# A change to a kernel

A Trainium2 kernel in Tile for eight cores. Each change is traced through the code before it is run; then its result is given, and at the end why.

## The inputs

From the reference program:

~~~python
kernel_name = 'mk_perceiver_d1_seqx_r4_1cd5a0'
~~~

The reference program's inputs, by name, type and shape, before any split over the cores:

~~~text
x: bfloat16 [4, 64, 256]
ctx_512: bfloat16 [4, 1024, 128]
L0_xattn_Wq: bfloat16 [256, 1024]
L0_xattn_Wk: bfloat16 [128, 1024]
L0_xattn_Wv: bfloat16 [128, 1024]
L0_xattn_Wo: bfloat16 [1024, 256]
L0_xattn_bo: bfloat16 [256]
L0_attn_k: bfloat16 [2048, 256]
L0_attn_v: bfloat16 [2048, 256]
L0_ffn_router_w: bfloat16 [8, 256]
L0_ffn_w1: bfloat16 [8, 256, 1024]
L0_ffn_b1: bfloat16 [8, 1024]
L0_ffn_w2: bfloat16 [8, 1024, 256]
L0_ffn_b2: bfloat16 [8, 256]
~~~

## The kernel

This version passes the check below.

~~~python
from concourse import mybir
import concourse.bass as bass
from concourse.masks import make_identity
BF = mybir.dt.bfloat16
F32 = mybir.dt.float32
AF = mybir.ActivationFunctionType
ALU = mybir.AluOpType
AX = mybir.AxisListType
ET = mybir.EngineType
C8 = ("core_a", "core_b", "hbm")
GROUP = [list(range(8))]
DEN_MIN, DEN_MAX = 1e-20, 1e20
def input_shard_spec():
    return {
        "x": (("core_a", "core_b"), "hbm", None),
        "ctx_512": (("core_a", "core_b"), None, None),
        "L0_attn_k": (C8, None),
        "L0_ffn_w1": (C8, None, None),
        "L0_ffn_b1": (C8, None),
        "L0_ffn_w2": (C8, None, None),
        "L0_ffn_b2": (C8, None),
    }
def kernel(tc, ins, outs):
    nc = tc.nc
    out = outs[0]
    with tc.sbuf_pool(name="sb", bufs=1) as sb, \
         tc.sbuf_pool(name="wk2", bufs=2) as wk, \
         tc.tile_pool(name="psM", bufs=3, space=bass.MemoryType.PSUM) as psM, \
         tc.tile_pool(name="psX", bufs=1, space=bass.MemoryType.PSUM) as psX, \
         tc.manual_schedule(engines={ET.PE, ET.DVE, ET.Activation, ET.Pool}):
        psS_cm = tc.tile_pool(name="psS", bufs=2, space=bass.MemoryType.PSUM)
        psS = psS_cm.__enter__()
        def pm(shape, dt=F32):
            return psM.tile(shape, dt, tag="m", name="m")
        def gather(dst, src, **kw):
            with tc.collective(replica_groups=GROUP, shared_outs=[dst], sems=1) as cc:
                (r,) = cc.sems
                inc = cc.remote_dma_broadcast_einops(dst, src, remote_sem=r, **kw)
                cc.wait_inc(r, inc, acquire=[dst])
        nc.scalar.preload_act_table_set("natural_log_exp_and_others")
        x_sb = sb.tile([32, 256], BF, name="x_sb")
        nc.sync.dma_start(out=x_sb[:], in_=ins["x"][0])
        wk0 = sb.tile([128, 256], BF, name="wk0")
        nc.gpsimd.dma_start(out=wk0[:], in_=ins["L0_xattn_Wk"][:, 0:256])
        wqv = ins["L0_xattn_Wq"][:, :].rearrange("(a p) c -> p a c", p=128)
        wq0 = sb.tile([128, 2, 256], BF, name="wq0")
        nc.sync.dma_start(out=wq0[:], in_=wqv[:, :, 0:256])
        ctx = sb.tile([128, 8, 128], BF, name="ctx")
        nc.sync.dma_start(out=ctx[:], in_=ins["ctx_512"][0].rearrange("(p a) c -> p a c", p=128))
        wkr = sb.tile([128, 768], BF, name="wkr")
        nc.gpsimd.dma_start(out=wkr[:], in_=ins["L0_xattn_Wk"][:, 256:1024])
        wqr = sb.tile([128, 2, 768], BF, name="wqr")
        nc.sync.dma_start(out=wqr[:], in_=wqv[:, :, 256:1024])
        ksh = sb.tile([128, 2, 256], BF, name="ksh")
        nc.sync.dma_start(out=ksh[:], in_=ins["L0_attn_k"][:, :].rearrange("(p a) c -> p a c", p=128))
        wv = sb.tile([128, 1024], BF, name="wv")
        nc.sync.dma_start(out=wv[:], in_=ins["L0_xattn_Wv"][:, :])
        wo = sb.tile([128, 8, 256], BF, name="wo")
        nc.sync.dma_start(out=wo[:], in_=ins["L0_xattn_Wo"][:, :].rearrange("(a p) c -> p a c", p=128))
        vv = ins["L0_attn_v"][:, :].rearrange("(r p a) c -> p r a c", p=128, a=2)
        vsb = [sb.tile([128, 4, 2, 256], BF, name="vsb%d" % h) for h in range(2)]
        nc.sync.dma_start(out=vsb[0][:], in_=vv[:, 0:4])
        onesb = sb.tile([128, 256], BF, name="onesb")
        nc.vector.memset(onesb[:], 1.0)
        eps = sb.tile([128, 1], F32, name="eps")
        nc.vector.memset(eps[:], 1e-5)
        idb = sb.tile([128, 128], BF, name="idb")
        make_identity(nc, idb[:])
        idf = sb.tile([128, 128], F32, name="idf")
        nc.gpsimd.tensor_copy(idf[:], idb[:])
        qbd = sb.tile([128, 8, 2, 32], BF, name="qbd")
        nc.vector.memset(qbd[:], 0.0)
        meanb = sb.tile([128, 128], BF, name="meanb")
        nc.vector.memset(meanb[:], 1.0 / 256)
        mhalf = sb.tile([32, 1], F32, name="mhalf")
        nc.vector.memset(mhalf[:], -0.5)
        ctx1 = sb.tile([128, 8, 130], BF, name="ctx1")
        nc.vector.memset(ctx1[:, :, 128:130], 1.0)
        hello = sb.tile([1, 8], BF, name="hello")
        nc.vector.memset(hello[:], 0.0)
        hello_all = sb.tile([1, 8, 8], BF, name="hello_all")
        gather(hello_all[:], hello[:], repeat="R p f -> S p R f")
        bo = sb.tile([1, 256], BF, name="bo")
        nc.gpsimd.dma_start(out=bo[:], in_=ins["L0_xattn_bo"][:].unsqueeze(0))
        wr = sb.tile([8, 256], BF, name="wr")
        nc.gpsimd.dma_start(out=wr[:], in_=ins["L0_ffn_router_w"][:, :])
        nc.gpsimd.tensor_copy(ctx1[:, :, 0:128], ctx[:])
        b1 = sb.tile([1, 1024], BF, name="b1")
        nc.gpsimd.dma_start(out=b1[:], in_=ins["L0_ffn_b1"][:, :])
        b2 = sb.tile([1, 256], BF, name="b2")
        nc.gpsimd.dma_start(out=b2[:], in_=ins["L0_ffn_b2"][:, :])
        same = sb.tile([128, 128], F32, name="same")
        nc.gpsimd.memset(same[:], 0.0)
        for b in range(4):
            nc.gpsimd.memset(same[32 * b:32 * b + 32, 32 * b:32 * b + 32], 1.0)
        wcol_i = sb.tile([128, 64], mybir.dt.int32, name="wcol_i")
        nc.gpsimd.iota(wcol_i[:].rearrange("q (a r p) -> q a r p", a=2, r=2), [[16, 2], [32, 2], [1, 16]], base=0, channel_multiplier=0)
        wcol = sb.tile([128, 64], F32, name="wcol")
        nc.gpsimd.tensor_copy(wcol[:], wcol_i[:])
        zerob = sb.tile([128, 1], BF, name="zerob")
        nc.gpsimd.memset(zerob[:], 0.0)
        junk = psX.tile([128, 512], F32, name="junk")
        def warm(n, cols=128):
            for _ in range(n):
                nc.tensor.matmul(junk[:, 0:cols], lhsT=onesb[:, 0:128], rhs=onesb[:, 0:cols], start=True, stop=True)
        warm(20)
        st = sb.tile([32, 6], F32, name="st")
        nc.vector.bn_stats(st[:], x_sb[:])
        mv = sb.tile([32, 2], F32, name="mv")
        nc.vector.bn_aggr(mv[:], st[:])
        lv = sb.tile([32, 1], F32, name="lv")
        nc.scalar.activation(lv[:], mv[:, 1:2], AF.Ln, bias=eps[0:32], scale=1.0)
        rs = sb.tile([32, 1], F32, name="rs")
        nc.scalar.activation(rs[:], lv[:], AF.Exp, scale=-0.5)
        xn = sb.tile([32, 256], BF, name="xn")
        nc.vector.tensor_scalar(xn[:], x_sb[:], mv[:, 0:1], rs[:], op0=ALU.subtract, op1=ALU.mult)
        wkT = sb.tile([128, 8, 128], BF, name="wkT")
        qp = sb.tile([128, 512], BF, name="qp")
        xnT = sb.tile([128, 2, 32], BF, name="xnT")
        ctxT = sb.tile([128, 8, 128], BF, name="ctxT")
        def wk_transpose(ps, p0, p1):
            for p in range(p0, p1):
                src = wk0[:, p * 128:(p + 1) * 128] if p < 2 else wkr[:, (p - 2) * 128:(p - 1) * 128]
                nc.tensor.transpose(ps[:, p - p0, :], src, idb[:])
        def q_heads(p0, p1, fill=0):
            q_ps = pm([128, p1 - p0, 32])
            for p in range(p0, p1):
                for a in range(2):
                    w = wq0[:, a, p * 128:(p + 1) * 128] if p < 2 else wqr[:, a, (p - 2) * 128:(p - 1) * 128]
                    nc.tensor.matmul(q_ps[:, p - p0, :], lhsT=w, rhs=xnT[:, a, :], start=(a == 0), stop=(a == 1))
            nc.vector.tensor_scalar(qbd[0:64, p0:p1, 0, :], q_ps[0:64], 0.125, None, op0=ALU.mult)
            nc.vector.tensor_scalar(qbd[64:128, p0:p1, 1, :], q_ps[64:128], 0.125, None, op0=ALU.mult)
        def q_fold(p0, p1):
            qp_ps = pm([128, p1 - p0, 64])
            for p in range(p0, p1):
                nc.tensor.matmul(qp_ps[:, p - p0, :], lhsT=wkT[:, p, :], rhs=qbd[:, p].rearrange("k a t -> k (a t)"),
                                 start=True, stop=True)
            nc.vector.tensor_copy(qp[:, p0 * 64:p1 * 64], qp_ps[:].rearrange("k p t -> k (p t)"))
        wk_ps = pm([128, 2, 128], BF)
        wk_transpose(wk_ps, 0, 2)
        nc.scalar.copy(wkT[:, 0:2], wk_ps[:])
        warm(3)
        xnT_ps = pm([128, 2, 32], BF)
        for a in range(2):
            nc.tensor.transpose(xnT_ps[:, a, :], xn[:, a * 128:(a + 1) * 128], idb[0:32, 0:32])
        nc.vector.tensor_copy(xnT[:], xnT_ps[:])
        ct_ps = [psS.tile([128, 4, 128], BF, tag="s", name="ct") for _ in range(2)]
        for a in range(4):
            nc.tensor.transpose(ct_ps[0][:, a, :], ctx[:, a, :], idb[:])
        nc.scalar.copy(ctxT[:, 0:4], ct_ps[0][:])
        q_heads(0, 2)
        for a in range(4):
            nc.tensor.transpose(ct_ps[1][:, a, :], ctx[:, 4 + a, :], idb[:])
        nc.scalar.copy(ctxT[:, 4:8], ct_ps[1][:])
        q_fold(0, 2)
        wkr_ps = pm([128, 6, 128], BF)
        wk_transpose(wkr_ps, 2, 8)
        nc.scalar.copy(wkT[:, 2:8], wkr_ps[:])
        PTs = [None] * 4
        OT = sb.tile([128, 512], BF, name="OT")
        aT = sb.tile([128, 8, 32], BF, name="aT")
        os = [None] * 4
        den = sb.tile([128, 4], F32, name="den")
        rden = sb.tile([128, 4], F32, name="rden")
        def scores(i, cuts=(0, 8)):
            s_ps = psS.tile([128, 8, 128], F32, tag="s", name="s")
            for a in range(8):
                nc.tensor.matmul(s_ps[:, a, :], lhsT=ctxT[:, a, :], rhs=qp[:, i * 128:(i + 1) * 128], start=True, stop=True)
            PT = sb.tile([128, 8, 128], BF, name="PT%d" % i)
            for lo, hi in zip(cuts, cuts[1:]):
                nc.scalar.activation(PT[:, lo:hi].rearrange("k a m -> k (a m)"), s_ps[:, lo:hi].rearrange("k a m -> k (a m)"), AF.Exp)
            PTs[i] = PT
        def values(i, PT=None):
            PT = PT or PTs[i]
            o_ps = pm([128, 129])
            for a in range(8):
                nc.tensor.matmul(o_ps[:], lhsT=PT[:, a, :], rhs=ctx1[:, a, 0:129], start=(a == 0), stop=(a == 7))
            nc.vector.reciprocal(rden[:, i:i + 1], o_ps[:, 128:129])
            nc.vector.tensor_copy(den[:, i:i + 1], o_ps[:, 128:129])
            o = wk.tile([128, 128], BF, name="o")
            nc.vector.tensor_scalar(o[:], o_ps[:, 0:128], rden[:, i:i + 1], None, op0=ALU.mult)
            os[i] = o
        def heads_T(i):
            oT_ps = pm([128, 128], BF)
            nc.tensor.transpose(oT_ps[:], os[i][:], idb[:])
            nc.vector.tensor_copy(OT[:, i * 128:(i + 1) * 128], oT_ps[:])
        def heads(i):
            a_ps = pm([128, 2, 64])
            for p in range(2 * i, 2 * i + 2):
                nc.tensor.matmul(a_ps[:, p - 2 * i, :], lhsT=wv[:, p * 128:(p + 1) * 128], rhs=OT[:, p * 64:(p + 1) * 64],
                                 start=True, stop=True)
            nc.vector.tensor_copy(aT[0:64, 2 * i:2 * i + 2], a_ps[0:64, :, 0:32])
            nc.vector.tensor_copy(aT[64:128, 2 * i:2 * i + 2], a_ps[64:128, :, 32:64])
        scores(0)
        q_heads(2, 8)
        gp = sb.tile([128, 2, 256], BF, name="gp")
        for c in range(2):
            g_ps = pm([128, 256])
            for a in range(2):
                nc.tensor.matmul(g_ps[:], lhsT=ksh[:, a, c * 128:(c + 1) * 128], rhs=ksh[:, a, :], start=(a == 0), stop=(a == 1))
            if c == 0:
                q_fold(2, 4)
                scores(1)
            nc.vector.tensor_copy(gp[:, c, :], g_ps[:])
        q_fold(4, 8)
        kTs = sb.tile([128, 2, 2, 128], BF, name="kTs")
        kT = sb.tile([128, 8, 2, 2, 128], BF, name="kT")
        kt_ps = pm([128, 2, 2, 128], BF)
        for c in range(2):
            for a in range(2):
                nc.tensor.transpose(kt_ps[:, c, a, :], ksh[:, a, c * 128:(c + 1) * 128], idb[:])
        nc.vector.tensor_copy(kTs[:], kt_ps[:])
        gs = sb.tile([128, 64], BF, name="gs")
        gpv = gp[:].rearrange("p a (s f) -> p (a s) f", f=64)
        G = sb.tile([128, 2, 256], BF, name="G")
        Gv = G[:].rearrange("p a (s f) -> p (a s) f", f=64)
        kTv = kT[:].rearrange("p r c a n -> p r (c a n)")
        w1 = sb.tile([128, 2, 1024], BF, name="w1")
        w2 = sb.tile([128, 8, 256], BF, name="w2")
        with tc.collective(replica_groups=GROUP, shared_outs=[gs[:], kTv, Gv], shared_ins=[gpv], sems=3) as cc:
            rg, rk, ra = cc.sems
            inc_g = cc.remote_dma_broadcast_einops(gs[:], gpv, remote_sem=rg, reduce="R p S f -> S p f", op=ALU.add)
            inc_k = cc.remote_dma_broadcast_einops(kTv, kTs[:].rearrange("p c a n -> p (c a n)"), remote_sem=rk, repeat="R p f -> S p R f")
            cc.wait_inc(rg, inc_g, acquire=[gs[:]], acquire_for_writing=[gpv])
            inc_a = cc.remote_dma_broadcast_einops(Gv, gs[:], remote_sem=ra, repeat="R p f -> S p R f")
            for late in (vsb[1][0:1, 0, 0, 0:2], w1[0:1, 0, 0:2], w2[0:1, 0, 0:2]):
                nc.gpsimd.memset(late, 0.0)
            nc.sync.dma_start(out=vsb[1][:], in_=vv[:, 4:8])
            nc.sync.dma_start(out=w1[:], in_=ins["L0_ffn_w1"][0].rearrange("(a p) c -> p a c", p=128))
            nc.sync.dma_start(out=w2[:], in_=ins["L0_ffn_w2"][0].rearrange("(a p) c -> p a c", p=128))
            cc.wait_inc(rk, inc_k, acquire=[kTv])
            cc.wait_inc(ra, inc_a, acquire=[Gv])
        def proj_out(x1_ps, p0, p1, start=False):
            for p in range(p0, p1):
                for c in range(2):
                    nc.tensor.matmul(x1_ps[:, c, :], lhsT=wo[:, p, c * 128:(c + 1) * 128], rhs=aT[:, p, :],
                                     start=False, stop=(p == 7 and c == 1))
        def skip_in(x1_ps, start):
            for c in range(2):
                cs = slice(c * 128, (c + 1) * 128)
                nc.tensor.matmul(x1_ps[:, c, :], lhsT=x_sb[:, cs], rhs=idb[0:32, 0:32], start=(start and c == 0), stop=False)
                nc.tensor.matmul(x1_ps[:, c, :], lhsT=bo[:, cs], rhs=onesb[0:1, 0:32], start=False, stop=False)
        values(0)
        scores(2)
        heads_T(0)
        wrT_ps = pm([128, 2, 8], BF)
        for a in range(2):
            nc.tensor.transpose(wrT_ps[:, a, :], wr[:, a * 128:(a + 1) * 128], idb[0:8, 0:8])
        wrT = sb.tile([128, 2, 8], F32, name="wrT")
        nc.vector.tensor_copy(wrT[:], wrT_ps[:])
        heads(0)
        values(1)
        scores(3, (0, 4, 8))
        heads_T(1)
        warm(1)
        heads(1)
        x1_ps = psS.tile([128, 2, 32], F32, tag="s", name="x1_ps")
        values(2)
        skip_in(x1_ps[:], True)
        proj_out(x1_ps[:], 0, 4)
        heads_T(2)
        warm(2)
        heads(2)
        values(3)
        proj_out(x1_ps[:], 4, 6)
        warm(3)
        heads_T(3)
        warm(4)
        heads(3)
        warm(3)
        proj_out(x1_ps[:], 6, 8)
        nc.scalar.preload_act_table(AF.Gelu)
        psS_cm.__exit__(None, None, None)
        psH_cm = tc.tile_pool(name="psH", bufs=4, space=bass.MemoryType.PSUM)
        psH = psH_cm.__enter__()
        x1b = sb.tile([128, 2, 32], BF, name="x1b")
        x1T = sb.tile([128, 2, 32], F32, name="x1T")
        x1l = sb.tile([128, 2, 32], BF, name="x1l")
        xcT = sb.tile([128, 2, 32], BF, name="xcT")
        prod = sb.tile([128, 2, 32], BF, name="prod")
        n2 = sb.tile([32, 1], F32, name="n2")
        rn = sb.tile([32, 1], BF, name="rn")
        scn = sb.tile([128, 16, 32], F32, name="scn")
        scs = sb.tile([128, 16, 32], F32, name="scs")
        g2 = sb.tile([128, 16, 32], BF, name="g2")
        def stage2(x1_ps, x2_ps, main):
            fill = warm if main else (lambda n: None)
            nc.vector.tensor_copy(x1b[:], x1_ps[:])
            nc.vector.tensor_copy(x1T[:], x1_ps[:])
            fill(4)
            mu_ps = pm([128, 32])
            for a in range(2):
                nc.tensor.matmul(mu_ps[:], lhsT=meanb[:], rhs=x1b[:, a, :], start=(a == 0), stop=(a == 1))
            nc.vector.tensor_tensor(xcT[:], x1T[:], mu_ps[:].unsqueeze(1).to_broadcast([128, 2, 32]), op=ALU.subtract)
            fill(4)
            gx_ps = pm([128, 2, 32])
            for c in range(2):
                for a in range(2):
                    nc.tensor.matmul(gx_ps[:, c, :], lhsT=G[:, a, c * 128:(c + 1) * 128], rhs=xcT[:, a, :],
                                     start=(a == 0), stop=(a == 1))
            nc.vector.tensor_tensor(prod[:], gx_ps[:], xcT[:], op=ALU.mult)
            sc_ps = [psH.tile([128, 8, 32], F32, tag="h", name="sc") for _ in range(2)]
            def bank_scores(j0, j1):
                for j in range(j0, j1):
                    for a in range(2):
                        nc.tensor.matmul(sc_ps[j // 8][:, j % 8, :], lhsT=kT[:, j // 2, a, j % 2, :], rhs=xcT[:, a, :],
                                         start=(a == 0), stop=(a == 1))
            bank_scores(0, 8)
            n2_ps = pm([32, 1])
            for a in range(2):
                nc.tensor.matmul(n2_ps[:], lhsT=prod[:, a, :], rhs=onesb[:, 0:1], start=(a == 0), stop=(a == 1))
            nc.vector.tensor_scalar(n2[:], n2_ps[:], 1.0 / 2048, None, op0=ALU.mult)
            if main:
                nc.gpsimd.tensor_tensor(rn[:], n2[:], mhalf[:], op=ALU.pow)
            else:
                nc.scalar.activation(n2[:], n2[:], AF.Ln)
                nc.scalar.activation(rn[:], n2[:], AF.Exp, scale=-0.5)
            nc.scalar.copy(scs[:, 0:8], sc_ps[0][:])
            bank_scores(8, 16)
            nc.scalar.copy(scs[:, 8:16], sc_ps[1][:])
            nc.vector.tensor_tensor(x1l[:], x1T[:], x1b[:], op=ALU.subtract)
            for c in range(2):
                nc.tensor.matmul(x2_ps[:, c, :], lhsT=idb[:], rhs=x1b[:, c, :], start=(c == 0), stop=False)
                nc.tensor.matmul(x2_ps[:, c, :], lhsT=idb[:], rhs=x1l[:, c, :], start=False, stop=False)
            if main:
                flag_count()
            fill(1)
            rb_ps = pm([128, 32])
            nc.tensor.matmul(rb_ps[:], lhsT=rn[:].to_broadcast([32, 128]), rhs=idb[0:32, 0:32], start=True, stop=True)
            for h in range(2):
                hs = slice(8 * h, 8 * h + 8)
                nc.vector.tensor_tensor(scn[:, hs], scs[:, hs], rb_ps[:].unsqueeze(1).to_broadcast([128, 8, 32]), op=ALU.mult)
                nc.scalar.activation(g2[:, hs], scn[:, hs], AF.Gelu)
            if main:
                ffn1_bias(0)
                ffn1_bias(1)
            fill(7)
            nc.scalar.preload_act_table_set("natural_log_exp_and_others")
            for h in range(2):
                for j in range(8 * h, 8 * h + 8):
                    for c in range(2):
                        nc.tensor.matmul(x2_ps[:, c, :], lhsT=vsb[h][:, j // 2 - 4 * h, j % 2, c * 128:(c + 1) * 128], rhs=g2[:, j, :],
                                         start=False, stop=(j == 15 and c == 1))
        bad1 = sb.tile([128, 4], F32, name="bad1")
        bad2 = sb.tile([128, 4], F32, name="bad2")
        badc = sb.tile([128, 1], F32, name="badc")
        badb = sb.tile([128, 1], BF, name="badb")
        flag = sb.tile([1, 1], mybir.dt.int32, name="flag")
        def flag_count():
            nc.vector.tensor_scalar(bad1[:], den[:], DEN_MAX, None, op0=ALU.is_gt)
            nc.vector.scalar_tensor_tensor(bad2[:], den[:], DEN_MIN, bad1[:], op0=ALU.is_lt, op1=ALU.add, accum_out=badc[:])
            nc.vector.tensor_copy(badb[:], badc[:])
            fl_ps = pm([1, 1])
            nc.tensor.matmul(fl_ps[:], lhsT=badb[:], rhs=onesb[:, 0:1], start=True, stop=True)
            nc.vector.tensor_copy(flag[:], fl_ps[:])
        hT = sb.tile([128, 8, 256], BF, name="hT")
        h_ps = [None] * 4
        def ffn1_bias(q):
            h_ps[q] = psH.tile([128, 2, 256], F32, tag="h", name="h")
            for jj in range(2):
                j = 2 * q + jj
                nc.tensor.matmul(h_ps[q][:, jj, :], lhsT=b1[:, j * 128:(j + 1) * 128], rhs=onesb[0:1, 0:256],
                                 start=(jj == 0), stop=False)
        x2_ps = pm([128, 2, 32])
        stage2(x1_ps, x2_ps, True)
        sel = sb.tile([128, 2, 32], BF, name="sel")
        nc.gpsimd.memset(sel[:], 0.0)
        E32 = sb.tile([128, 32], F32, name="E32")
        uw = sb.tile([128, 2, 32], F32, name="uw")
        u = sb.tile([128, 2], F32, name="u")
        Lm = sb.tile([128, 2, 64], F32, name="Lm")
        with nc.allow_low_precision("sums of zeros and a one"):
            nc.vector.tensor_reduce(sel[:, 0, 0:16], idb[:].rearrange("q (r p) -> q p r", p=16), axis=AX.X, op=ALU.add)
        nc.vector.tensor_copy(sel[:, 1, 16:32], sel[:, 0, 0:16])
        nc.vector.tensor_reduce(E32[:], idb[:].rearrange("q (g n) -> q n g", n=32), axis=AX.X, op=ALU.add)
        nc.vector.tensor_tensor(uw[:], wcol[:].rearrange("q (a n) -> q a n", a=2), E32[:].unsqueeze(1).to_broadcast([128, 2, 32]), op=ALU.mult)
        nc.vector.tensor_reduce(u[:], uw[:], axis=AX.X, op=ALU.add)
        for a in range(2):
            nc.vector.tensor_scalar(Lm[:, a, :], wcol[:], u[:, a:a + 1], None, op0=ALU.is_lt)
        rv = nc.values_load(flag[0:1, 0:1], engines=(ET.PE, ET.Activation, ET.DVE), min_val=0, max_val=1024,
                            skip_runtime_bounds_check_because="it counts 512 entries, at most twice each")
        with tc.If(rv > 0):
            for i in range(4):
                s_ps = [pm([128, 512]) for _ in range(2)]
                mx = wk.tile([128, 2], F32, name="mx")
                for j in range(2):
                    nc.tensor.matmul(s_ps[j][:], lhsT=qp[:, i * 128:(i + 1) * 128],
                                     rhs=ctxT[:, 4 * j:4 * j + 4, :].rearrange("c a m -> c (a m)"), start=True, stop=True)
                    nc.vector.tensor_reduce(mx[:, j:j + 1], s_ps[j][:], axis=AX.X, op=ALU.max)
                nmx = wk.tile([128, 1], F32, name="nmx")
                nc.vector.tensor_reduce(nmx[:], mx[:], axis=AX.X, op=ALU.max, negate=True)
                P = wk.tile([128, 8, 128], BF, name="P")
                for j in range(2):
                    nc.scalar.activation(P[:, 4 * j:4 * j + 4].rearrange("k a m -> k (a m)"), s_ps[j][:], AF.Exp, bias=nmx[:], scale=1.0)
                for j in range(2):
                    PT_ps = pm([128, 4, 128], BF)
                    for a in range(4):
                        nc.tensor.transpose(PT_ps[:, a, :], P[:, 4 * j + a, :], idb[:])
                    nc.vector.tensor_copy(PTs[i][:, 4 * j:4 * j + 4], PT_ps[:])
                values(i)
                heads_T(i)
                heads(i)
            x1m_ps = pm([128, 2, 32])
            skip_in(x1m_ps[:], True)
            proj_out(x1m_ps[:], 0, 8)
            stage2(x1m_ps, x2_ps, False)
        x2b = sb.tile([128, 2, 32], BF, name="x2b")
        nc.vector.tensor_copy(x2b[:], x2_ps[:])
        x2T = sb.tile([128, 2, 32], F32, name="x2T")
        nc.vector.tensor_copy(x2T[:], x2_ps[:])
        warm(2)
        mu2_ps = pm([128, 32])
        for a in range(2):
            nc.tensor.matmul(mu2_ps[:], lhsT=meanb[:], rhs=x2b[:, a, :], start=(a == 0), stop=(a == 1))
        x2c = sb.tile([128, 2, 32], F32, name="x2c")
        nc.vector.tensor_tensor(x2c[:], x2T[:], mu2_ps[:].unsqueeze(1).to_broadcast([128, 2, 32]), op=ALU.subtract)
        sq = sb.tile([128, 2, 32], BF, name="sq")
        nc.vector.tensor_tensor(sq[:], x2c[:], x2c[:], op=ALU.mult)
        warm(4)
        v_ps = pm([128, 33])
        nc.tensor.matmul(v_ps[:, 32:33], lhsT=meanb[:], rhs=zerob[:], start=True, stop=False)
        for a in range(2):
            nc.tensor.matmul(v_ps[0:32, 32:33], lhsT=sq[:, a, :], rhs=meanb[:, 0:1], start=False, stop=False)
        for a in range(2):
            nc.tensor.matmul(v_ps[:, 0:32], lhsT=meanb[:], rhs=sq[:, a, :], start=False, stop=(a == 1))
        lv3 = sb.tile([128, 33], F32, name="lv3")
        nc.scalar.activation(lv3[:], v_ps[:], AF.Ln, bias=eps[:], scale=1.0)
        rb3 = sb.tile([128, 33], F32, name="rb3")
        nc.scalar.activation(rb3[:], lv3[:], AF.Exp, scale=-0.5)
        xn3 = sb.tile([128, 64], BF, name="xn3")
        l_ps = pm([32, 8])
        for a in range(2):
            nc.tensor.matmul(l_ps[:], lhsT=x2c[:, a, :], rhs=wrT[:, a, :], start=(a == 0), stop=(a == 1))
        lm = sb.tile([32, 1], F32, name="lm")
        nc.vector.tensor_reduce(lm[:], l_ps[:], axis=AX.X, op=ALU.max, negate=True)
        nc.vector.tensor_tensor(xn3[:].rearrange("c (a t) -> c a t", a=2), x2c[:], rb3[:, 0:32].unsqueeze(1).to_broadcast([128, 2, 32]), op=ALU.mult)
        xg = sb.tile([128, 8, 64], BF, name="xg")
        ptok = sb.tile([128, 2], F32, name="ptok")
        r3 = rb3[0:32, 32:33]
        lmr = sb.tile([32, 1], F32, name="lmr")
        nc.vector.tensor_tensor(lmr[:], lm[:], r3, op=ALU.mult)
        ex = sb.tile([32, 8], F32, name="ex")
        es = sb.tile([32, 1], F32, name="es")
        nc.scalar.activation(ex[:], l_ps[:], AF.Exp, bias=lmr[:], scale=r3, accum_out=es[:])
        nc.scalar.preload_act_table(AF.Gelu)
        nc.vector.reciprocal(es[:], es[:])
        pr = sb.tile([32, 8], F32, name="pr")
        nc.vector.tensor_scalar(pr[:], ex[:], es[:], None, op0=ALU.mult)
        pad = sb.tile([1, 2], F32, name="pad")
        with tc.collective(replica_groups=GROUP, shared_outs=[xg[:], ptok[:]], sems=2) as cc:
            rx, rp = cc.sems
            inc_x = cc.remote_dma_broadcast_einops(xg[:], xn3[:], remote_sem=rx, repeat="R p f -> S p R f")
            inc_p = 0
            for a in range(2):
                inc_p += cc.remote_dma_broadcast_einops(ptok[:, a:a + 1], pr[16 * a:16 * a + 16, :].unsqueeze(2), remote_sem=rp,
                                                        rearrange="R p S f -> S (R p) f")
            cc.wait_inc(rx, inc_x, acquire=[xg[:]])
            nc.gpsimd.memset(pad[:], 0.0)
            cc.wait_inc(rp, inc_p, acquire=[ptok[:]])
        ffn1_bias(2)
        ffn1_bias(3)
        y_ps = [pm([128, 256]) for _ in range(2)]
        for a in range(2):
            nc.tensor.matmul(y_ps[a][:], lhsT=onesb[0:1, 0:128], rhs=b2[:], start=True, stop=False)
        warm(14)
        xgv = xg[:].rearrange("c r (h a p) -> c h a r p", h=2, a=2)
        for j in range(8):
            q, jj = j // 2, j % 2
            for h in range(2):
                for a in range(2):
                    nc.tensor.matmul(h_ps[q][:, jj, a * 128:(a + 1) * 128], lhsT=w1[:, h, j * 128:(j + 1) * 128],
                                     rhs=xgv[:, h, a], start=False, stop=(h == 1 and a == 1 and jj == 1))
            if jj == 1:
                nc.scalar.activation(hT[:, j - 1:j + 1, :], h_ps[q][:], AF.Gelu)
        def ffn2(j):
            for a in range(2):
                nc.tensor.matmul(y_ps[a][:], lhsT=hT[:, j, a * 128:(a + 1) * 128], rhs=w2[:, j, :], start=False, stop=(j == 7))
        rhsE = sb.tile([128, 2, 32], F32, name="rhsE")
        nc.vector.tensor_tensor(rhsE[:], E32[:].unsqueeze(1).to_broadcast([128, 2, 32]), ptok[:].unsqueeze(2).to_broadcast([128, 2, 32]), op=ALU.mult)
        for j in range(2):
            ffn2(j)
        pb_ps = pm([128, 66])
        nc.tensor.matmul(pb_ps[:, 0:64], lhsT=same[:], rhs=rhsE[:].rearrange("q a n -> q (a n)"), start=True, stop=False)
        nc.tensor.matmul(pb_ps[:, 64:66], lhsT=idf[:], rhs=ptok[:], start=False, stop=True)
        cmp = sb.tile([128, 64], F32, name="cmp")
        eqm = sb.tile([128, 64], F32, name="eqm")
        rk = sb.tile([128, 2], F32, name="rk")
        re = sb.tile([128, 2], F32, name="re")
        for a in range(2):
            nc.vector.tensor_scalar(cmp[:], pb_ps[:, 0:64], pb_ps[:, 64 + a:65 + a], 0.0, op0=ALU.is_gt, op1=ALU.add, accum_out=rk[:, a:a + 1])
            nc.vector.scalar_tensor_tensor(eqm[:], pb_ps[:, 0:64], pb_ps[:, 64 + a:65 + a], Lm[:, a, :], op0=ALU.is_equal, op1=ALU.mult,
                                           accum_out=re[:, a:a + 1])
        nc.vector.tensor_tensor(rk[:], rk[:], re[:], op=ALU.add)
        gt = sb.tile([128, 2], F32, name="gt")
        nc.vector.scalar_tensor_tensor(gt[:], rk[:], 16.5, ptok[:], op0=ALU.is_lt, op1=ALU.mult)
        for j in range(2, 8):
            ffn2(j)
        yg = [sb.tile([128, 256], BF, name="yg%d" % a) for a in range(2)]
        yr = sb.tile([128, 2, 256], BF, name="yr")
        nc.vector.tensor_scalar(yg[0][:], y_ps[0][:], gt[:, 0:1], None, op0=ALU.mult)
        nc.scalar.activation(yg[1][:], y_ps[1][:], AF.Copy, scale=gt[:, 1:2])
        with tc.collective(replica_groups=GROUP, shared_outs=[yr[:]], sems=1) as cc:
            (r,) = cc.sems
            inc = 0
            for a in range(2):
                inc += cc.remote_dma_broadcast_einops(yr[:, a, :], yg[a][:], remote_sem=r, rearrange="R (S p) f -> S (R p) f")
            cc.wait_inc(r, inc, acquire=[yr[:]])
        f_ps = [psH.tile([32, 128], F32, tag="h", name="f") for _ in range(2)]
        for c in range(2):
            nc.tensor.matmul(f_ps[c][:], lhsT=x2T[:, c, :], rhs=idf[:], start=True, stop=False)
        warm(10)
        for c in range(2):
            for a in range(2):
                nc.tensor.matmul(f_ps[c][:], lhsT=sel[:, a, :], rhs=yr[:, a, c * 128:(c + 1) * 128], start=False, stop=(a == 1))
        fo = [sb.tile([32, 128], BF, name="fo%d" % c) for c in range(2)]
        nc.vector.tensor_copy(fo[0][:], f_ps[0][:])
        nc.scalar.copy(fo[1][:], f_ps[1][:])
        fall = sb.tile([32, 8, 256], BF, name="fall")
        with tc.collective(replica_groups=GROUP, shared_outs=[fall[:]], sems=1) as cc:
            (r,) = cc.sems
            inc = 0
            for c in range(2):
                inc += cc.remote_dma_broadcast_einops(fall[:, :, c * 128:(c + 1) * 128], fo[c][:], remote_sem=r, repeat="R p f -> S p R f")
            cc.wait_inc(r, inc, acquire=[fall[:]])
        nc.sync.dma_start(out=out[:, :, :].flatten().rearrange("(r t c) -> t r c", r=8, t=32), in_=fall[:])
        psH_cm.__exit__(None, None, None)
~~~

## The check

Each version is built for the chip and then run in the instruction-level simulator with its race detector on. The run must end, and the outputs must be finite and agree with the reference within bounds. A version can fail by a data race, a semaphore race, a deadlock, NaN or inf, wrong values, a read of memory that it has not written, or a refusal by the build. The simulator fills memory that was never written with NaN and refuses most reads of bytes that still belong to an earlier tile. Tile gives a tile its slot at its first write; tiles of one tag take their slots in the order in which the code first writes them, while other ready work may be reordered; a deadlock over slots is found when the kernel is built.

## Change 1, to the kernel above

~~~diff
--- before.py
+++ after.py
@@ -79,7 +79,17 @@
         hello = sb.tile([1, 8], BF, name="hello")
         nc.vector.memset(hello[:], 0.0)
         hello_all = sb.tile([1, 8, 8], BF, name="hello_all")
-        gather(hello_all[:], hello[:], repeat="R p f -> S p R f")
+        gs = sb.tile([128, 64], BF, name="gs")
+        kT = sb.tile([128, 8, 2, 2, 128], BF, name="kT")
+        kTv = kT[:].rearrange("p r c a n -> p r (c a n)")
+        G = sb.tile([128, 2, 256], BF, name="G")
+        Gv = G[:].rearrange("p a (s f) -> p (a s) f", f=64)
+        gp = sb.tile([128, 2, 256], BF, name="gp")
+        gpv = gp[:].rearrange("p a (s f) -> p (a s) f", f=64)
+        cc_cm = tc.collective(replica_groups=GROUP, shared_outs=[hello_all[:], gs[:], kTv, Gv], shared_ins=[gpv], sems=4)
+        cc = cc_cm.__enter__()
+        rh, rg, rk, ra = cc.sems
+        inc_h = cc.remote_dma_broadcast_einops(hello_all[:], hello[:], remote_sem=rh, repeat="R p f -> S p R f")
         bo = sb.tile([1, 256], BF, name="bo")
         nc.gpsimd.dma_start(out=bo[:], in_=ins["L0_xattn_bo"][:].unsqueeze(0))
         wr = sb.tile([8, 256], BF, name="wr")
@@ -193,7 +203,6 @@
             nc.vector.tensor_copy(aT[64:128, 2 * i:2 * i + 2], a_ps[64:128, :, 32:64])
         scores(0)
         q_heads(2, 8)
-        gp = sb.tile([128, 2, 256], BF, name="gp")
         for c in range(2):
             g_ps = pm([128, 256])
             for a in range(2):
@@ -204,32 +213,26 @@
             nc.vector.tensor_copy(gp[:, c, :], g_ps[:])
         q_fold(4, 8)
         kTs = sb.tile([128, 2, 2, 128], BF, name="kTs")
-        kT = sb.tile([128, 8, 2, 2, 128], BF, name="kT")
         kt_ps = pm([128, 2, 2, 128], BF)
         for c in range(2):
             for a in range(2):
                 nc.tensor.transpose(kt_ps[:, c, a, :], ksh[:, a, c * 128:(c + 1) * 128], idb[:])
         nc.vector.tensor_copy(kTs[:], kt_ps[:])
-        gs = sb.tile([128, 64], BF, name="gs")
-        gpv = gp[:].rearrange("p a (s f) -> p (a s) f", f=64)
-        G = sb.tile([128, 2, 256], BF, name="G")
-        Gv = G[:].rearrange("p a (s f) -> p (a s) f", f=64)
-        kTv = kT[:].rearrange("p r c a n -> p r (c a n)")
         w1 = sb.tile([128, 2, 1024], BF, name="w1")
         w2 = sb.tile([128, 8, 256], BF, name="w2")
-        with tc.collective(replica_groups=GROUP, shared_outs=[gs[:], kTv, Gv], shared_ins=[gpv], sems=3) as cc:
-            rg, rk, ra = cc.sems
-            inc_g = cc.remote_dma_broadcast_einops(gs[:], gpv, remote_sem=rg, reduce="R p S f -> S p f", op=ALU.add)
-            inc_k = cc.remote_dma_broadcast_einops(kTv, kTs[:].rearrange("p c a n -> p (c a n)"), remote_sem=rk, repeat="R p f -> S p R f")
-            cc.wait_inc(rg, inc_g, acquire=[gs[:]], acquire_for_writing=[gpv])
-            inc_a = cc.remote_dma_broadcast_einops(Gv, gs[:], remote_sem=ra, repeat="R p f -> S p R f")
-            for late in (vsb[1][0:1, 0, 0, 0:2], w1[0:1, 0, 0:2], w2[0:1, 0, 0:2]):
-                nc.gpsimd.memset(late, 0.0)
-            nc.sync.dma_start(out=vsb[1][:], in_=vv[:, 4:8])
-            nc.sync.dma_start(out=w1[:], in_=ins["L0_ffn_w1"][0].rearrange("(a p) c -> p a c", p=128))
-            nc.sync.dma_start(out=w2[:], in_=ins["L0_ffn_w2"][0].rearrange("(a p) c -> p a c", p=128))
-            cc.wait_inc(rk, inc_k, acquire=[kTv])
-            cc.wait_inc(ra, inc_a, acquire=[Gv])
+        inc_g = cc.remote_dma_broadcast_einops(gs[:], gpv, remote_sem=rg, reduce="R p S f -> S p f", op=ALU.add)
+        inc_k = cc.remote_dma_broadcast_einops(kTv, kTs[:].rearrange("p c a n -> p (c a n)"), remote_sem=rk, repeat="R p f -> S p R f")
+        cc.wait_inc(rh, inc_h, acquire=[hello_all[:]])
+        cc.wait_inc(rg, inc_g, acquire=[gs[:]], acquire_for_writing=[gpv])
+        inc_a = cc.remote_dma_broadcast_einops(Gv, gs[:], remote_sem=ra, repeat="R p f -> S p R f")
+        for late in (vsb[1][0:1, 0, 0, 0:2], w1[0:1, 0, 0:2], w2[0:1, 0, 0:2]):
+            nc.gpsimd.memset(late, 0.0)
+        nc.sync.dma_start(out=vsb[1][:], in_=vv[:, 4:8])
+        nc.sync.dma_start(out=w1[:], in_=ins["L0_ffn_w1"][0].rearrange("(a p) c -> p a c", p=128))
+        nc.sync.dma_start(out=w2[:], in_=ins["L0_ffn_w2"][0].rearrange("(a p) c -> p a c", p=128))
+        cc.wait_inc(rk, inc_k, acquire=[kTv])
+        cc.wait_inc(ra, inc_a, acquire=[Gv])
+        cc_cm.__exit__(None, None, None)
         def proj_out(x1_ps, p0, p1, start=False):
             for p in range(p0, p1):
                 for c in range(2):
@@ -299,7 +302,7 @@
                     nc.tensor.matmul(gx_ps[:, c, :], lhsT=G[:, a, c * 128:(c + 1) * 128], rhs=xcT[:, a, :],
                                      start=(a == 0), stop=(a == 1))
             nc.vector.tensor_tensor(prod[:], gx_ps[:], xcT[:], op=ALU.mult)
-            sc_ps = [psH.tile([128, 8, 32], F32, tag="h", name="sc") for _ in range(2)]
+            sc_ps = [psH.tile([128, 8, 32], F32, tag="h", name="sc") if main else pm([128, 8, 32]) for _ in range(2)]
             def bank_scores(j0, j1):
                 for j in range(j0, j1):
                     for a in range(2):
@@ -332,9 +335,9 @@
                 nc.vector.tensor_tensor(scn[:, hs], scs[:, hs], rb_ps[:].unsqueeze(1).to_broadcast([128, 8, 32]), op=ALU.mult)
                 nc.scalar.activation(g2[:, hs], scn[:, hs], AF.Gelu)
             if main:
-                ffn1_bias(0)
-                ffn1_bias(1)
-            fill(7)
+                for q in range(4):
+                    ffn1_bias(q)
+            fill(10)
             nc.scalar.preload_act_table_set("natural_log_exp_and_others")
             for h in range(2):
                 for j in range(8 * h, 8 * h + 8):
@@ -379,7 +382,7 @@
             nc.vector.tensor_scalar(Lm[:, a, :], wcol[:], u[:, a:a + 1], None, op0=ALU.is_lt)
         rv = nc.values_load(flag[0:1, 0:1], engines=(ET.PE, ET.Activation, ET.DVE), min_val=0, max_val=1024,
                             skip_runtime_bounds_check_because="it counts 512 entries, at most twice each")
-        with tc.If(rv > 0):
+        with tc.If(rv > 0, preferred_fallthrough_block=False):
             for i in range(4):
                 s_ps = [pm([128, 512]) for _ in range(2)]
                 mx = wk.tile([128, 2], F32, name="mx")
@@ -457,31 +460,31 @@
             cc.wait_inc(rx, inc_x, acquire=[xg[:]])
             nc.gpsimd.memset(pad[:], 0.0)
             cc.wait_inc(rp, inc_p, acquire=[ptok[:]])
-        ffn1_bias(2)
-        ffn1_bias(3)
         y_ps = [pm([128, 256]) for _ in range(2)]
         for a in range(2):
             nc.tensor.matmul(y_ps[a][:], lhsT=onesb[0:1, 0:128], rhs=b2[:], start=True, stop=False)
-        warm(14)
+        warm(9)
         xgv = xg[:].rearrange("c r (h a p) -> c h a r p", h=2, a=2)
-        for j in range(8):
-            q, jj = j // 2, j % 2
-            for h in range(2):
-                for a in range(2):
-                    nc.tensor.matmul(h_ps[q][:, jj, a * 128:(a + 1) * 128], lhsT=w1[:, h, j * 128:(j + 1) * 128],
-                                     rhs=xgv[:, h, a], start=False, stop=(h == 1 and a == 1 and jj == 1))
-            if jj == 1:
-                nc.scalar.activation(hT[:, j - 1:j + 1, :], h_ps[q][:], AF.Gelu)
+        def ffn1(q):
+            for jj in range(2):
+                j = 2 * q + jj
+                for h in range(2):
+                    for a in range(2):
+                        nc.tensor.matmul(h_ps[q][:, jj, a * 128:(a + 1) * 128], lhsT=w1[:, h, j * 128:(j + 1) * 128],
+                                         rhs=xgv[:, h, a], start=False, stop=(h == 1 and a == 1 and jj == 1))
+            nc.scalar.activation(hT[:, 2 * q:2 * q + 2, :], h_ps[q][:], AF.Gelu)
+        ffn1(0)
+        ffn1(1)
         def ffn2(j):
             for a in range(2):
                 nc.tensor.matmul(y_ps[a][:], lhsT=hT[:, j, a * 128:(a + 1) * 128], rhs=w2[:, j, :], start=False, stop=(j == 7))
         rhsE = sb.tile([128, 2, 32], F32, name="rhsE")
         nc.vector.tensor_tensor(rhsE[:], E32[:].unsqueeze(1).to_broadcast([128, 2, 32]), ptok[:].unsqueeze(2).to_broadcast([128, 2, 32]), op=ALU.mult)
-        for j in range(2):
-            ffn2(j)
         pb_ps = pm([128, 66])
         nc.tensor.matmul(pb_ps[:, 0:64], lhsT=same[:], rhs=rhsE[:].rearrange("q a n -> q (a n)"), start=True, stop=False)
         nc.tensor.matmul(pb_ps[:, 64:66], lhsT=idf[:], rhs=ptok[:], start=False, stop=True)
+        ffn1(2)
+        ffn1(3)
         cmp = sb.tile([128, 64], F32, name="cmp")
         eqm = sb.tile([128, 64], F32, name="eqm")
         rk = sb.tile([128, 2], F32, name="rk")
@@ -493,7 +496,7 @@
         nc.vector.tensor_tensor(rk[:], rk[:], re[:], op=ALU.add)
         gt = sb.tile([128, 2], F32, name="gt")
         nc.vector.scalar_tensor_tensor(gt[:], rk[:], 16.5, ptok[:], op0=ALU.is_lt, op1=ALU.mult)
-        for j in range(2, 8):
+        for j in range(8):
             ffn2(j)
         yg = [sb.tile([128, 256], BF, name="yg%d" % a) for a in range(2)]
         yr = sb.tile([128, 2, 256], BF, name="yr")
~~~

### Trace

1. The diff, hunk by hunk.
 - Hello hunk: the `gather` call, with its own collective and its own wait, goes. `gs`, `kT`, `G`, `gp` and their views are declared here. One collective `cc_cm` opens with `shared_outs=[hello_all[:], gs[:], kTv, Gv]`, `shared_ins=[gpv]`, `sems=4`, and the hello send is issued on `rh`.
 - The later declarations of `gp`, `kT`, `gs`, `G` go.
 - The three-semaphore collective becomes bare statements on the already open `cc`. The wait on `rh` follows the sends on `rg` and `rk`; `__exit__` comes after the wait on `ra`.
 - `sc_ps` takes tag `h` in the main pass and tag `m` in the fallback.
 - `ffn1_bias(2)` and `ffn1_bias(3)` move into the main `stage2`; the fill goes from 7 to 10.
 - `tc.If` gains `preferred_fallthrough_block=False`.
 - The first FFN layer becomes `ffn1(q)`; quarters 2 and 3 follow `pb_ps`, and all of `ffn2` follows the rank arithmetic. `warm(14)` becomes `warm(9)`.

2. Names and space. `gs`, `kT`, `G` and `gp` keep their shapes: 128, 8192, 1024 and 1024 bytes per partition. They come from `sb` with `bufs=1`, so nothing grows. `cc` is rebound by the later `with tc.collective(...) as cc`, but `cc_cm.__exit__` has run before that. The semaphore name `rk` is rebound to a tile only after `cc.wait_inc(rk, ...)`. `gather` is left without a caller, which is harmless. Closed.

3. Tag `h`, four slots, in order of first write: `sc0`, `sc1`, `h0`, `h1`, `h2`, `h3`, `f0`, `f1`. `sc0` and `sc1` take two slots, and `h0` and `h1` take the other two. Does `h2` wait for something behind itself? It needs the slot of `sc0`, whose only reader is `nc.scalar.copy(scs[:, 0:8], sc_ps[0][:])`. That copy needs only `bank_scores(0, 8)`, which precedes on PE. `h3` needs the copy of `sc1` in the same way. The copies stand before `ffn1_bias` in the text, so there is no cycle. `f0` and `f1` come after the Gelu reads of `h_ps`.

4. The fallback can no longer use tag `h`, because all four slots hold open FFN groups. It uses `pm`, three slots, with `x2_ps` holding one. `x1m_ps` takes the second and is freed by the copies into `x1b` and `x1T`. `mu_ps` and `gx_ps` are read by Vector operations and freed. Then first writes run `sc0`, `n2_ps`, `sc1`, `rb_ps`. At the write of `sc1` the slots hold `x2_ps`, `sc0` and `n2_ps`. `sc0` is copied by `nc.scalar.copy(scs[:, 0:8], ...)` and `n2_ps` is read by the Vector `tensor_scalar` into `n2`; both reads precede the second `bank_scores`. `rb_ps` then follows with a slot free. No cycle.

5. PSUM accumulation. An `h` tile is 2 * 256 * 4 = 2048 bytes, one whole bank. `start=(jj == 0)` clears the bits of the bank, and the `jj == 1` bias overwrites its clear columns. The Trainium skill, on the PSUM page, gives this rule: a matmul with the first flag clears its own bank's bits for the quadrants that it writes. The groups now stay open across `tc.If`, but psM, psX and psH use 3 + 1 + 4 = 8 separate banks, so nothing in the branch clears them. `ffn1(0)` to `ffn1(3)` add onto the bias; the last matmul has `jj == 1`, `h == 1`, `a == 1`. Values are unchanged.

6. The tail. `y_ps` holds two `pm` slots and `pb_ps` the third; `x2_ps`, `v_ps` and `l_ps` have readers before. `pb_ps` needs `rhsE` and `ptok`, and neither depends on `ffn1(2)`. `ffn2(j)` for 0 to 7 follows every `hT` write. PE waits for Pool and Vector work that is ahead of it. Closed.

7. The collective. What does the opening tell the peers? The operands split into buffers that peers write, `shared_outs`, and a buffer that they read, `shared_ins=[gpv]`. `kTs` and `gs` as sources are in no `shared_ins`, so those sends read locally. `gpv` is the source of `reduce="R p S f -> S p f"`: the result on core S needs slice S of `gp` from all eight cores, so the declaration marks it as read from outside. `acquire_for_writing=[gpv]` after the wait on `rg` fits this, since the owner may write again only once the readers are done.

8. In the earlier code both `nc.vector.tensor_copy(gp[:, c, :], g_ps[:])`, for c = 0 and c = 1, stand before `with tc.collective(...)`. The readiness given at the opening therefore covers written bytes. Now `cc_cm.__enter__()` stands before the first projection of the kernel, while those copies come after `scores(0)` and `q_heads(2, 8)`. At the opening, `gp` holds nothing.

9. Does a later line tell a peer that this core's `gp` is complete? Between the copies and the reduction there is no further opening. `inc_h` was issued before any `gp` write, so its arrival proves only that the sender opened the collective. `cc.wait_inc(rh, ...)` moreover follows the reduction's issue. The dependency on the local copies orders core S only after its own `gp`. Core R's copy, c = 1 for instance, against core S's read of R's bytes has no semaphore between them in the printed lines. `rg` counts after the reads.

10. Does the equal speed of the cores close this? No; engines on different cores share no order without a semaphore. The Trainium skill states on the DMA page that between DMAs the ordering a kernel author has is the completion semaphore. The builder's code for readiness is left out: a handshake issued at the operation rather than at the opening would close the gap. The printed lines put the declaration at the opening.

11. Other shared buffers. `hello_all`, `gs`, `kT` and `G` have no earlier accesses, so early permission for peers to write them is sound. `inc_a` reads `gs` after `wait_inc(rg)`, and `kTs` is read locally after its Vector copy. Each semaphore carries one operation, so no wait can be met by the wrong increment.

12. Weighing. The slot orders and the accumulation groups hold. The riskiest access is the cross-core read of `gp`, whose readiness is declared before it is written. The printed lines give no order between one core's copies and another core's reduction read. On nearly equal cores the bytes are probably written by then, so an unordered-access report is likelier than NaN. A refusal of the unwritten `shared_ins`, or a handshake at the operation, stays possible. The forecast is a data race on `gp`.

Verdict before the run: it fails with a data race (chance of passing: 37 in 100).

### Result

The version failed with a data race.

~~~text
concourse.bass_interp.WorkerRaceCondition: Worker process crashed during simulation: 1 (exit code 1), 2 (exit code 1), 3 (exit code 1), 4 (exit code 1), 5 (exit code 1), 6 (exit code 1), 7 (exit code 1), 8 (exit code 1)
Worker 1 raised bass_rust.RaceCondition: Multi-core race on gp_158: prior op issued by core 0, current op issued by core 7 (detected on core 0)
READ(gp_158) without proper synchronization with prior op WRITE(gp_158) which is core 0 DVE instruction #19, but this READ is only synchronized with core 0 DVE instructions through #0.
Prior Instruction I-313 : DVE TensorCopy wait:S[PE_88]>=81 out=[dt.bfloat16@gp_158_set+256:[[512, 128], [1, 256]]] in=[dt.float32@m_310_set:[[256, 128], [1, 256]]]  update:S[DVE_88]++1 layer=timed_kernel
Current Instruction I-329 :  PL RemoteDMABroadcastHostgenTriggerAnt wait:S[DVE_88]>=19 out=[dt.bfloat16@gs_155_set:[[64, 128], [1, 64]]] in=[dt.bfloat16@gp_158_set:[[512, 128], [1, 512]]] contiguous_bytes=128 remote_sem=102 remote_sem_name=collective_1_88 local_sem_update=SyncUpdate(sync_type='semaphore', id=131, ant_name='DMAHOSTGEN2_88', update_mode='sem-add-imm', update_value=16, update_reg=None) src_stride_d=128 src_stride_i=262144 src_stride_j=0 dst_stride_s=0 dst_stride_i=262144 dst_stride_j=0 dim_i=128 dim_j=1 dst_shared=False cce=1 cce_dtype=6 replica_group_size=8 port_peer_only=False  [cut]
Prior Instruction Traceback:
File "kernel.py", line 213, in kernel
nc.vector.tensor_copy(gp[:, c, :], g_ps[:])
Current Instruction Traceback:
File "kernel.py", line 223, in kernel
inc_g = cc.remote_dma_broadcast_einops(gs[:], gpv, remote_sem=rg, reduce="R p S f -> S p f", op=ALU.add)
~~~

## Trying a fix

Steps 8 and 9 found this: `READ(gp_158)` is core 7's reduction, `WRITE(gp_158)` core 0's DVE #19, the c = 1 copy, against readiness through #0. `shared_ins=[gpv]` must open after the copies. Hello and `kT` keep the early opening; separate slots protect the pending `rk` wait.

~~~diff
--- before.py
+++ after.py
@@ -87,7 +87,7 @@
         gp = sb.tile([128, 2, 256], BF, name="gp")
         gpv = gp[:].rearrange("p a (s f) -> p (a s) f", f=64)
-        cc_cm = tc.collective(replica_groups=GROUP, shared_outs=[hello_all[:], gs[:], kTv, Gv], shared_ins=[gpv], sems=4)
+        cc_cm = tc.collective(replica_groups=GROUP, shared_outs=[hello_all[:], kTv], sems=2)
         cc = cc_cm.__enter__()
-        rh, rg, rk, ra = cc.sems
+        rh, rk = cc.sems
         inc_h = cc.remote_dma_broadcast_einops(hello_all[:], hello[:], remote_sem=rh, repeat="R p f -> S p R f")
         bo = sb.tile([1, 256], BF, name="bo")
@@ -221,7 +221,12 @@
         w1 = sb.tile([128, 2, 1024], BF, name="w1")
         w2 = sb.tile([128, 8, 256], BF, name="w2")
-        inc_g = cc.remote_dma_broadcast_einops(gs[:], gpv, remote_sem=rg, reduce="R p S f -> S p f", op=ALU.add)
         inc_k = cc.remote_dma_broadcast_einops(kTv, kTs[:].rearrange("p c a n -> p (c a n)"), remote_sem=rk, repeat="R p f -> S p R f")
         cc.wait_inc(rh, inc_h, acquire=[hello_all[:]])
+        cc.wait_inc(rk, inc_k, acquire=[kTv])
+        cc_cm.__exit__(None, None, None)
+        cc_cm = tc.collective(replica_groups=GROUP, shared_outs=[gs[:], Gv], shared_ins=[gpv], sems=4)
+        cc = cc_cm.__enter__()
+        _, _, rg, ra = cc.sems
+        inc_g = cc.remote_dma_broadcast_einops(gs[:], gpv, remote_sem=rg, reduce="R p S f -> S p f", op=ALU.add)
         cc.wait_inc(rg, inc_g, acquire=[gs[:]], acquire_for_writing=[gpv])
         inc_a = cc.remote_dma_broadcast_einops(Gv, gs[:], remote_sem=ra, repeat="R p f -> S p R f")
@@ -231,5 +236,4 @@
         nc.sync.dma_start(out=w1[:], in_=ins["L0_ffn_w1"][0].rearrange("(a p) c -> p a c", p=128))
         nc.sync.dma_start(out=w2[:], in_=ins["L0_ffn_w2"][0].rearrange("(a p) c -> p a c", p=128))
-        cc.wait_inc(rk, inc_k, acquire=[kTv])
         cc.wait_inc(ra, inc_a, acquire=[Gv])
         cc_cm.__exit__(None, None, None)
~~~

The second opening follows both copies into `gp`, so its readiness covers every byte that the peers pull. Hello and `kT` still use the early opening. No memory is added, and at most four semaphores are open. If slots go by position, `rg` and `ra` stay apart from `rk`, whose count may still be pending. Two unused semaphores, or a later fault that the race hid, remain as risks. Chance of passing: 80 in 100.

The patched version passed the check.

The pass confirms that opening after both copies orders the peers' reads of `gp`; the patched version was not run on a chip. The patch cures the fault. It gives up the early readiness of `G`, declares `gs` late as well, and sends `kT` before the reduction. That "separate slots protect the pending `rk` wait" is a guess at left-out lines: no run tested `sems=4` alone.

## Why change 1 failed

A broadcast with `reduce=` is a read of the peers' sources, so each source must be complete before its owner's readiness reaches the readers. A wait on a core's own copy says nothing of another core's. That the opening with `shared_ins` carries this readiness is read from the code and borne out by the runs; the builder's code is not printed. Before the change both copies stood ahead of that opening.

The same missing order would leave a core free, on a chip, to read a peer's slice before the peer's copy has written it, so the report names a real hazard and is more than an objection of the checker.

The trace in hindsight. Steps 8 and 9 decided it, and they hold. Step 10 left open a handshake at the operation and step 12 a refusal of the unwritten `shared_ins`; the result settles both against. Step 7 took the role of the opening from the declared operands, and step 10 admitted that the builder's code is left out; the patched version, which opens a second collective after the copies and passes, supports that reading. Step 7 is wrong in calling every buffer in `shared_outs` one that peers write, and step 11 in speaking of permission for peers to write `gs`: with `reduce=` each core fills its own `gs` by pulling from the peers' `gp`. That slip does not touch the verdict. The trace named no second fault, and none showed. The slot order and accumulation of steps 3 to 6 bear on lines that the patch leaves alone, and the patched version passes with them.

To carry over. When a collective is opened earlier or merged with another, check for each buffer in `shared_ins` that the local writes which the peers are to read still stand before the opening, or that a later signal from the owner orders them before those reads. A local wait on one's own copy orders nothing about the peers' copies.
